# A change to a kernel

A Trainium2 kernel in Tile for eight cores. Each change is traced through the code before it is run; then its result is given, and at the end why.

## The inputs

From the reference program:

~~~python
kernel_name = 'mk_prb_d1_jaxref_r4_21e582'
~~~

The reference program's inputs, by name, type and shape, before any split over the cores:

~~~text
L0_attn_x: bfloat16 [4, 1024, 256]
L0_attn_Wq: bfloat16 [256, 256]
L0_attn_bq: bfloat16 [256]
L0_attn_Wk: bfloat16 [256, 256]
L0_attn_bk: bfloat16 [256]
L0_attn_Wv: bfloat16 [256, 256]
L0_attn_bv: bfloat16 [256]
L0_attn_Wo: bfloat16 [256, 256]
L0_attn_bo: bfloat16 [256]
L0_ffn_Wr: bfloat16 [256, 8]
L0_ffn_W1: bfloat16 [8, 256, 1024]
L0_ffn_b1: bfloat16 [8, 1024]
L0_ffn_W2: bfloat16 [8, 1024, 256]
L0_ffn_b2: bfloat16 [8, 256]
~~~

## The kernel

This version passes the check below.

~~~python
from collections import deque
import numpy as np
import ml_dtypes
from contextlib import ExitStack
from concourse import mybir
import concourse.bass as bass
F32 = mybir.dt.float32
BF = mybir.dt.bfloat16
I32 = mybir.dt.int32
U32 = mybir.dt.uint32
ACT = mybir.ActivationFunctionType
ALU = mybir.AluOpType
AX = mybir.AxisListType
ET = mybir.EngineType
GROUPS = [list(range(8))]
ALL8 = ("core_a", "core_b", "hbm")
GELU_AT = 47
N_A = 56
BOUND = (70.0 * 16.0) ** 2
def input_shard_spec():
    return {
        "L0_ffn_W1": (ALL8, None, None),
        "L0_ffn_b1": (ALL8, None),
        "L0_ffn_W2": (ALL8, None, None),
        "L0_ffn_b2": (ALL8, None),
    }
def _constants():
    b = ml_dtypes.bfloat16
    p = np.arange(128)
    ident = np.eye(128)
    upper = (p[:, None] < p[None, :]).astype(np.float32)
    iota = np.broadcast_to(p[None, :], (128, 128))
    perm = np.zeros((2, 128, 128))
    for a in range(2):
        for j in range(4):
            for i in range(16):
                perm[a, (2 * j + a) * 16 + i, 32 * j + i] = 1.0
    m = np.arange(32)
    blk = (p[:, None] // 16 == m[None, :] // 4).astype(np.float32)
    col = np.broadcast_to(np.arange(32)[None, :], (128, 32))
    row = np.broadcast_to(p[:, None], (128, 32))
    cb = np.concatenate([ident, upper, iota, perm[0], perm[1], blk, col, row], axis=1)
    cf = np.zeros((128, 96), np.float32)
    par = (p % 32) // 16
    quad = p // 32
    for a in range(2):
        cf[:, a] = par == a
        cf[:, 2 + a] = (par != a) & (p % 16 < 2)
        for s in range(2):
            cf[:, 4 + 2 * a + s] = (par == a) & (quad % 2 == s)
        for s in range(4):
            cf[:, 8 + 4 * a + s] = (par == a) & (quad == s)
    for k in range(5):
        cf[:, 16 + 7 * k:23 + 7 * k] = np.arange(1, 8)[None, :] * 2.0 ** (12 - 3 * k)
    inv = 1.0 / 10000.0 ** (np.arange(0, 16, 2, dtype=np.float32) / np.float32(16))
    fr = np.arange(1024, dtype=np.float32)[:, None] * inv[None, :]
    fr = np.repeat(fr, 2, axis=1).T
    cos = np.cos(fr)
    sin = np.sin(fr)
    sin[0::2] *= -1.0
    rope = np.stack([cos, sin], axis=1)
    rope = np.concatenate([rope, rope[:, :, :512]], axis=2)
    rope = np.tile(rope, (8, 1, 1))
    return cb.astype(b), cf, rope.astype(b)
def kernel(tc, ins, outs):
    nc = tc.nc
    V, S, P, T, D = nc.vector, nc.scalar, nc.gpsimd, nc.tensor, nc.sync
    x_all = ins["L0_attn_x"][:, :, :].flatten_outer_dims()
    cb_np, cf_np, rope_np = _constants()
    cb_d = nc.inline_tensor(cb_np, name="k_cb")
    cf_d = nc.inline_tensor(cf_np, name="k_cf")
    rope_d = nc.inline_tensor(rope_np, name="k_rope")
    pid = D.partition_id()
    half = pid % 2
    NOSYNC = mybir.DependencyInfo(mybir.DependencyClass.NoSync, mybir.DependencyReason.DATA)
    with ExitStack() as es:
        sb = es.enter_context(tc.sbuf_pool(name="sb", bufs=1))
        wk = es.enter_context(tc.sbuf_pool(name="wk", bufs=3))
        nmp = es.enter_context(tc.sbuf_pool(name="nm", bufs=1))
        pp = es.enter_context(tc.sbuf_pool(name="pp", bufs=8))
        dr = es.enter_context(tc.tile_pool(name="dr", bufs=1, space=bass.MemoryType.DRAM))
        psS = es.enter_context(tc.psum_pool(name="psS", bufs=2))
        psA = es.enter_context(tc.psum_pool(name="psA", bufs=1))
        psM = es.enter_context(tc.psum_pool(name="psM", bufs=2))
        psC = es.enter_context(tc.psum_pool(name="psC", bufs=1))
        x8 = sb.tile([128, 8, 256], BF, name="x8")
        cb = sb.tile([128, 768], BF, name="cb")
        ident, upper, iota = cb[:, 0:128], cb[:, 128:256], cb[:, 256:384]
        perm = [cb[:, 384:512], cb[:, 512:640]]
        blk = cb[:, 640:672]
        wr = sb.tile([128, 2, 8], BF, name="wr")
        W = {nm: sb.tile([128, 2, 256], BF, name="w_" + nm) for nm in ("Wq", "Wk", "Wv")}
        WS = {nm: sb.tile([128, 2, 256], BF, name="ws_" + nm) for nm in ("Wq", "Wk")}
        brow = sb.tile([3, 256], BF, name="brow")
        brs = sb.tile([3, 256], BF, name="brs")
        rope = sb.tile([128, 2, 1024], BF, name="rope")
        cf = sb.tile([128, 96], F32, name="cf")
        bos = sb.tile([1, 2, 256], BF, name="bos")
        wo = sb.tile([128, 2, 256], BF, name="wo")
        w1 = sb.tile([128, 2, 1024], BF, name="w1")
        w2 = sb.tile([128, 8, 256], BF, name="w2")
        b1h = sb.tile([128, 8], BF, name="b1h")
        mhalf = sb.tile([128, 4], F32, name="mhalf")
        ones = sb.tile([128, 128], BF, name="ones")
        mv = sb.tile([128, 8, 2], F32, name="mv")
        rstd = sb.tile([128, 8], F32, name="rstd")
        nmr = sb.tile([128, 8], F32, name="nmr")
        xn = sb.tile([128, 8, 256], BF, name="xn")
        xnT = sb.tile([128, 2, 1024], BF, name="xnT")
        xT = sb.tile([128, 2, 512], BF, name="xT")
        warm = sb.tile([128, 2], F32, name="warm")
        bc = sb.tile([128, 2, 6], F32, name="bc")
        bvs = sb.tile([128, 2], BF, name="bvs")
        a2a_i = sb.tile([128, 8, 12], F32, name="a2a_i")
        a2a_o = sb.tile([128, 8, 12], F32, name="a2a_o")
        pay = sb.tile([128, 32, 7], BF, name="pay")
        one64 = sb.tile([128, 64], F32, name="one64")
        vv = sb.tile([128, 8, 16, 32], BF, name="vv")
        dense = dr.tile([4096, 256], BF, name="dense")
        z = sb.tile([128, 2048], BF, name="z")
        mxc = sb.tile([128, 2], F32, name="mxc")
        def wload(eng, tile, nm):
            eng.dma_start(out=tile[:], in_=ins[nm][:, :].rearrange("(c p) n -> p c n", p=128))
        def swap_pairs(copy, dst, src):
            a = src.rearrange("p (n two) -> p n two", two=2)
            o = dst.rearrange("p (n two) -> p n two", two=2)
            for i in range(2):
                copy(o[:, :, i], a[:, :, 1 - i])
        def flat(t):
            return t[:].rearrange("p c n -> p (c n)")
        def bn(t):
            st = wk.tile([128, 6], F32, name="st")
            V.bn_stats(st[:], x8[:, t, :])
            return st
        def aggr(t, st):
            V.bn_aggr(mv[:, t, :], st[:])
        def inv_std(hh):
            ve = wk.tile([128, 4], F32, name="ve")
            sl = slice(4 * hh, 4 * hh + 4)
            V.tensor_scalar(ve[:], mv[:, sl, 1], 1e-5, None, op0=ALU.add)
            P.tensor_tensor(rstd[:, sl], ve[:], mhalf[:], op=ALU.pow)
        def stats(hh):
            ts = range(4 * hh, 4 * hh + 4)
            prev = None
            for t in ts:
                st = bn(t)
                if prev is not None:
                    aggr(t - 1, prev)
                prev = st
            aggr(4 * hh + 3, prev)
            inv_std(hh)
        def neg_mean(hh, eng):
            sl = slice(4 * hh, 4 * hh + 4)
            if eng is V:
                V.scalar_tensor_tensor(nmr[:, sl], in0=mv[:, sl, 0], scalar=-1.0, in1=rstd[:, sl], op0=ALU.mult, op1=ALU.mult)
            else:
                P.tensor_tensor(nmr[:, sl], mv[:, sl, 0], rstd[:, sl], op=ALU.mult)
                P.tensor_scalar(nmr[:, sl], nmr[:, sl], -1.0, None, op0=ALU.mult)
        def xnorm(t, eng):
            eng.tensor_scalar(xn[:, t, :], x8[:, t, :], rstd[:, t:t + 1], nmr[:, t:t + 1], op0=ALU.mult, op1=ALU.add)
        def transposes(pool, tag, src, t0, copies):
            pt = pool.tile([128, 2, 512], BF, name=tag)
            for t in range(4):
                for c in range(2):
                    T.transpose(pt[:, c, 128 * t:128 * t + 128], src[:, t0 + t, 128 * c:128 * c + 128], ident)
            for c, copy in enumerate(copies):
                copy(c, pt)
        order = es.enter_context(ExitStack())
        order.enter_context(tc.manual_schedule(engines={ET.DVE, ET.Pool, ET.Activation, ET.SP}))
        if True:
            S.dma_start(out=cb[:, 0:736], in_=cb_d[:, :])
            D.dma_start(out=x8[:, 0:4, :], in_=x_all[bass.ds(pid * 512, 512), :].rearrange("(t p) d -> p t d", p=128))
            S.dma_start(out=wr[:], in_=ins["L0_ffn_Wr"][:, :].rearrange("(c p) e -> p c e", p=128))
            wload(S, W["Wq"], "L0_attn_Wq")
            wload(S, W["Wk"], "L0_attn_Wk")
            for i, nm in enumerate(("bq", "bk", "bv")):
                D.dma_start(out=brow[i:i + 1, :], in_=ins["L0_attn_" + nm][:].rearrange("(o n) -> o n", o=1))
            V.memset(warm[:], 0.0)
            P.memset(mhalf[:], -0.5)
            P.memset(ones[:], 1.0)
            P.memset(mxc[:], 0.0)
            P.memset(one64[:], 1.0)
            P.memset(z[:], 0.0)
            P.memset(vv[:, :, :, 16:32], 1.0)
            S.activation(warm[:, 0:1], warm[:, 1:2], ACT.Exp)
            D.dma_start(out=rope[:], in_=rope_d[:, :, bass.ds(half * 512, 1024)])
            D.dma_start(out=cf[:], in_=cf_d[:, :])
            D.dma_start(out=x8[:, 4:8, :], in_=x_all[bass.ds((pid // 2) * 1024 + (1 - half) * 512, 512), :].rearrange("(t p) d -> p t d", p=128))
            wload(D, W["Wv"], "L0_attn_Wv")
            D.dma_start(out=b1h[:], in_=ins["L0_ffn_b1"][0, :].rearrange("(p c) -> p c", p=128))
            D.dma_start(out=bos[:, 0, :], in_=ins["L0_attn_bo"][:].rearrange("(o n) -> o n", o=1))
            D.dma_start(out=bos[:, 1, :], in_=ins["L0_ffn_b2"][:, :])
            wload(D, wo, "L0_attn_Wo")
            D.dma_start(out=w1[:], in_=ins["L0_ffn_W1"][0, :, :].rearrange("(c p) n -> p c n", p=128))
            D.dma_start(out=w2[:], in_=ins["L0_ffn_W2"][0, :, :].rearrange("(p c) n -> p c n", p=128))
            swap_pairs(P.tensor_copy, brs[:], brow[:])
            transposes(psS, "s", x8, 0, [lambda c, pt: S.copy(xT[:], pt[:])])
            stats(0)
            swap_pairs(S.copy, flat(WS["Wq"]), flat(W["Wq"]))
            lg = psC.tile([128, 5, 8], F32, name="c")
            for t in range(4):
                for c in range(2):
                    T.matmul(lg[:, t, :], lhsT=xT[:, c, 128 * t:128 * t + 128], rhs=wr[:, c, :], start=(c == 0), stop=(c == 1))
            for c in range(2):
                T.matmul(lg[:, 4, :], lhsT=ones[:], rhs=wr[:, c, :], start=(c == 0), stop=(c == 1))
            bps = psM.tile([128, 2, 6], F32, name="m")
            for t in range(2):
                T.matmul(bps[:, t, 0:3], lhsT=brow[:, 128 * t:128 * t + 128], rhs=ident[0:3, 0:3], start=True, stop=True)
                T.matmul(bps[:, t, 3:6], lhsT=brs[:, 128 * t:128 * t + 128], rhs=ident[0:3, 0:3], start=True, stop=True)
            b48 = [128, 4, 8]
            b84 = [128, 8, 4]
            csum = wk.tile([128, 1, 8], F32, name="csum")
            lo = sb.tile([128, 4, 8], F32, name="lo")
            mx = wk.tile([128, 4], F32, name="mx")
            sm = wk.tile([128, 4], F32, name="sm")
            rc = wk.tile([128, 4], F32, name="rc")
            ex = sb.tile([128, 4, 8], F32, name="ex")
            V.tensor_copy(csum[:], lg[:, 4:5, :])
            V.tensor_tensor(lo[:], csum[:].to_broadcast(b48), mv[:, 0:4, 0:1].to_broadcast(b48), op=ALU.mult)
            V.tensor_tensor(lo[:], lg[:, 0:4, :], lo[:], op=ALU.subtract)
            neg_mean(0, V)
            V.tensor_tensor(lo[:], lo[:], rstd[:, 0:4].unsqueeze(2).to_broadcast(b48), op=ALU.mult)
            P.tensor_copy(a2a_i[:, :, 4:8], rstd[:, 0:4].unsqueeze(1).to_broadcast(b84))
            P.tensor_copy(a2a_i[:, :, 8:12], nmr[:, 0:4].unsqueeze(1).to_broadcast(b84))
            xnorm(0, V)
            V.tensor_reduce(mx[:], lo[:], axis=AX.X, op=ALU.max)
            xnorm(1, V)
            V.tensor_tensor(lo[:], lo[:], mx[:].unsqueeze(2).to_broadcast(b48), op=ALU.subtract)
            S.activation(ex[:], lo[:], ACT.Exp)
            xnorm(2, V)
            xnorm(3, V)
            V.tensor_reduce(sm[:], ex[:], axis=AX.X, op=ALU.add)
            S.copy(bc[:], bps[:])
            swap_pairs(S.copy, flat(WS["Wk"]), flat(W["Wk"]))
            V.reciprocal(rc[:], sm[:])
            V.tensor_tensor(a2a_i[:, :, 0:4].rearrange("p e t -> p t e"), ex[:], rc[:].unsqueeze(2).to_broadcast(b48), op=ALU.mult)
            transposes(psS, "s", xn, 0, [lambda c, pt: S.copy(xnT[:, 0, 0:512], pt[:, 0, :]), lambda c, pt: V.tensor_copy(xnT[:, 1, 0:512], pt[:, 1, :])])
            with tc.collective(replica_groups=GROUPS, shared_outs=[a2a_o[:]], sems=1) as cc:
                (r,) = cc.sems
                inc = cc.remote_dma_broadcast_einops(a2a_o[:], a2a_i[:], remote_sem=r, rearrange="R p S f -> S p R f")
                cc.wait_inc(r, inc, acquire=[a2a_o[:]])
            stats(1)
            neg_mean(1, P)
            for t in range(4, 8):
                xnorm(t, P)
            for i in range(4):
                D.dma_start(out=dense[:].rearrange("(p q) d -> p (q d)", p=128)[:, i * 2048:(i + 1) * 2048], in_=z[:])
        def ns(g, qb):
            return 4 if g % 2 == 0 and qb == 0 else 2
        kg = [sb.tile([128, 1024], BF, name="kg%d" % g) for g in range(4)]
        qs = [sb.tile([128, ns(g, 0), 512], BF, name="qs%d" % g) for g in range(4)]
        qf = [sb.tile([128, 512], BF, name="qf%d" % t) for t in range(2)]
        kf = [sb.tile([128, 1024], BF, name="kf%d" % t) for t in range(2)]
        tt = {}
        def proj(nm, t, sl, pool, act=False):
            n = sl.stop - sl.start
            if pool is psS:
                pab = psS.tile([128, 2, 512], F32, name="s")
                pa, pb = pab[:, 0, 0:n], pab[:, 1, 0:n]
            elif n == 256:
                pab = psM.tile([128, 2, 256], F32, name="m")
                pa, pb = pab[:, 0, :], pab[:, 1, :]
            else:
                pa = psM.tile([128, 512], F32, name="m")[:]
                pb = psM.tile([128, 512], F32, name="m")[:]
            for wt, ps in ((W["W" + nm], pa), (WS["W" + nm], pb)):
                for c in range(2):
                    T.matmul(ps, lhsT=wt[:, c, 128 * t:128 * t + 128], rhs=xnT[:, c, sl], start=(c == 0), stop=(c == 1))
            t1 = wk.tile([128, 512], BF, name="t1")[:, 0:n]
            t2 = wk.tile([128, 512], BF, name="t2")[:, 0:n]
            i = "qkv".index(nm)
            tt[nm] = (t1, t2)
            for k, (ps, to) in enumerate(((pa, t1), (pb, t2))):
                bias = bc[:, t, 3 * k + i:3 * k + i + 1]
                if act:
                    S.activation(to, ps, ACT.Identity, bias=bias)
                    V.tensor_tensor(to, to, rope[:, k, sl], op=ALU.mult)
                else:
                    V.scalar_tensor_tensor(to, in0=ps, scalar=bias, in1=rope[:, k, sl], op0=ALU.add, op1=ALU.mult)
                yield
        def kproj(t, hh, pool, eng, act=False):
            sl = slice(512 * hh, 512 * hh + 512)
            yield from proj("k", t, sl, pool, act)
            t1, t2 = tt["k"]
            eng.tensor_tensor(kf[t][:, sl], t1, t2, op=ALU.add)
            for a in range(2):
                eng.tensor_scalar(kg[2 * t + a][:, sl], kf[t][:, sl], cf[:, a:a + 1], cf[:, 2 + a:3 + a], op0=ALU.mult, op1=ALU.add)
        def qproj(t, qb, pool, eng):
            sl = slice(256 * qb, 256 * qb + 256)
            yield from proj("q", t, sl, pool)
            t1, t2 = tt["q"]
            eng.tensor_tensor(qf[t][:, sl], t1, t2, op=ALU.add)
            for a in range(2):
                g = 2 * t + a
                for s in range(ns(g, qb)):
                    c = (8 + 4 * a + s) if ns(g, qb) == 4 else (4 + 2 * a + s)
                    if eng is V:
                        V.tensor_scalar(qs[g][:, s, sl], qf[t][:, sl], cf[:, c:c + 1], None, op0=ALU.mult)
                    else:
                        eng.tensor_scalar(qs[g][:, s, sl], qf[t][:, sl], cf[:, c:c + 1], cf[:, 95:96], op0=ALU.mult, op1=ALU.add)
        def vproj(k2):
            ps = psM.tile([128, 2, 256], F32, name="m")
            for i in range(2):
                for c in range(2):
                    T.matmul(ps[:, i, :], lhsT=xnT[:, c, 128 * (2 * k2 + i):128 * (2 * k2 + i) + 128], rhs=W["Wv"][:, c, :], start=(c == 0), stop=(c == 1))
            V.tensor_copy(vv[:, 2 * k2:2 * k2 + 2, :, 0:16], ps[:].rearrange("p k (h i) -> p k h i", h=16))
            yield
        queue = deque()
        def fill(n=1):
            while n > 0 and queue:
                if next(queue[0][1], queue) is queue:
                    queue.popleft()
                else:
                    n -= 1
        def ensure(*keys):
            while any(k == key for k, _ in queue for key in keys):
                fill()
        def run(g):
            for _ in g:
                pass
        oT = [[sb.tile([128, 2, 256], BF, name="oT%d%d" % (qb, t)) for t in range(2)] for qb in range(2)]
        shuf = [16 + i % 16 for i in range(32)]
        state = {"last": None, "acc": None, "n": 0}
        pend = deque()
        ALLU = [(0, 2 * t + a, kc) for t in range(2) for kc in range(8) for a in range(2)]
        ALLU += [(1, a, kc) for kc in range(8) for a in range(2)]
        ALLU += [(1, 2 + a, kc) for a in range(2) for kc in range(8)]
        def scores(qb, g, kc):
            ensure(("k", g // 2, kc // 4), ("q", g // 2, qb))
            s = psS.tile([128, 4, 256], F32, name="s")
            for b in range(2):
                lo_, hi_ = (0, 128) if ns(g, qb) == 4 else (64 * b, 64 * b + 64)
                sl = slice(2 * b, 2 * b + 2) if ns(g, qb) == 4 else slice(0, 2)
                T.matmul(s[:, 2 * b:2 * b + 2, :], lhsT=kg[g][lo_:hi_, 128 * kc:128 * kc + 128], rhs=qs[g][lo_:hi_, sl, 256 * qb:256 * qb + 256], start=True, stop=True)
            p = pp.tile([128, 4, 256], BF, name="p")
            state["last"] = S.activation(p[:], s[:], ACT.Exp, scale=0.0625)
            pend.append((qb, g, kc, p))
        def pv(redo=False):
            qb, g, kc, p = pend.popleft()
            ensure(("v", kc // 2))
            t, a = g // 2, g % 2
            if a == 0 and kc == 0 and not redo:
                state["acc"] = psA.tile([128, 2, 256], F32, name="acc")
            acc = state["acc"]
            for j in range(4):
                i = T.matmul(acc[32 * j:32 * j + 32, a, :], lhsT=vv[:, kc, 8 * t + 2 * j + a, :], rhs=p[:, j, :], start=(a == 0 and kc == 0), stop=(kc == 7), skip_group_check=True)
                if kc == 0 and a == 0:
                    state[j] = i
                if kc == 0 and a == 1:
                    tc.add_manual_dep(i.ins, state[j].ins.name, NOSYNC, reason="the bank's first write clears its flags")
            if kc == 7 and (qb, t) == (1, 1):
                ensure(*[k for k, _ in queue if k[0] == "n"])
                run(normalise(qb, t, acc, a, a + 1))
            elif kc == 7 and a == 1:
                g = normalise(qb, t, acc, 0, 2)
                if redo:
                    run(g)
                else:
                    ensure(*[k for k, _ in queue if k[0] == "n"])
                    next(g)
                    queue.append((("n", qb, t), g))
        def normalise(qb, t, acc, a0, a1):
            n = 256 * (a1 - a0)
            accs = nmp.tile([128, 512], F32, name="accs")
            rs = nmp.tile([128, 512], F32, name="rs")
            r32 = nmp.tile([128, 512], F32, name="r32")
            src = acc[:, a0:a1, :].rearrange("p a n -> p (a n)")
            if n == 512:
                V.tensor_copy(accs[:, 0:n], src)
                src = accs[:, 0:n]
                yield
            V.stream_shuffle(rs[:, 0:n], src, mask=shuf)
            yield
            for c in range(0, n, 128):
                V.reciprocal(r32[:, c:c + 128], rs[:, c:c + 128])
                yield
            V.tensor_tensor(oT[qb][t][:, a0:a1, :].rearrange("p a n -> p (a n)"), src, r32[:, 0:n], op=ALU.mult)
            yield
        def att(n=1, redo=False):
            for _ in range(n):
                if state["n"] == len(ALLU):
                    return
                scores(*ALLU[state["n"]])
                state["n"] += 1
                if len(pend) >= 4:
                    pv(redo)
                    pv(redo)
        def flush(redo=False):
            while pend:
                pv(redo)
        run(kproj(0, 0, psS, V, act=True))
        run(qproj(0, 0, psS, V))
        att(1)
        transposes(psM, "m", xn, 4, [lambda c, pt: S.copy(xnT[:, :, 512:1024], pt[:])])
        att(1)
        todo = (("v", 0), ("k", 0, 1), ("v", 1), ("q", 1, 0), ("v", 2), ("k", 1, 0), ("v", 3), ("k", 1, 1), ("q", 0, 1), ("q", 1, 1))
        for key in todo:
            if key[0] == "v":
                queue.append((key, vproj(key[1])))
            else:
                queue.append((key, (kproj if key[0] == "k" else qproj)(key[1], key[2], psM, P)))
        sc = sb.tile([128, 8, 4], F32, name="sc")
        V.tensor_copy(sc[:], a2a_o[:, :, 0:4])
        scv = sc[:].rearrange("p r t -> p (r t)")
        hi_i = sb.tile([128, 32], I32, name="hi_i")
        lo_i = sb.tile([128, 32], I32, name="lo_i")
        V.tensor_single_scalar(hi_i[:], scv.bitcast(I32), 15, op=ALU.logical_shift_right)
        V.tensor_single_scalar(lo_i[:], scv.bitcast(I32), 32760, op=ALU.bitwise_and)
        key1 = sb.tile([128, 32], F32, name="key1")
        V.tensor_copy(key1[:], hi_i[:])
        key2 = sb.tile([128, 32], F32, name="key2")
        V.tensor_copy(key2[:], lo_i[:])
        b732 = [128, 7, 32]
        def search(key, name, passes):
            thr = sb.tile([128, 1], F32, name=name)
            V.memset(thr[:], 0.0)
            for k in range(passes):
                st = cf[:, 16 + 7 * k:23 + 7 * k]
                ge = wk.tile(b732, BF, name="ge")
                V.scalar_tensor_tensor(ge[:], in0=key[:].unsqueeze(1).to_broadcast(b732), scalar=thr[:], in1=st.unsqueeze(2).to_broadcast(b732), op0=ALU.subtract, op1=ALU.is_ge)
                cnt = wk.tile([128, 7], BF, name="cnt")
                with nc.allow_low_precision("counts up to 32 are exact in bf16"):
                    V.tensor_reduce(cnt[:], ge[:], axis=AX.X, op=ALU.add)
                tot = psC.tile([128, 7], F32, name="c")
                T.matmul(tot[:], lhsT=ones[:], rhs=cnt[:], start=True, stop=True)
                fill()
                att(1)
                junk = wk.tile([128, 7], F32, name="junk")
                n = wk.tile([128, 1], F32, name="n")
                V.tensor_scalar(junk[:], tot[:], 1023.5, None, op0=ALU.is_ge, op1=ALU.add, accum_out=n[:])
                V.scalar_tensor_tensor(thr[:], in0=n[:], scalar=float(2 ** (12 - 3 * k)), in1=thr[:], op0=ALU.mult, op1=ALU.add)
                att(1)
            return thr
        pay3 = pay[:].rearrange("p (r t) k -> p r t k", r=8)
        P.tensor_copy(pay[:, :, 0], cb[:, 704:736])
        P.tensor_copy(pay[:, :, 1], cb[:, 672:704])
        P.tensor_copy(pay3[:, :, :, 2], a2a_o[:, :, 0:4])
        for k in range(2):
            src = a2a_o[:, :, 4 + 4 * k:8 + 4 * k]
            P.tensor_copy(pay3[:, :, :, 3 + 2 * k], src)
            P.tensor_tensor(pay3[:, :, :, 4 + 2 * k], src, pay3[:, :, :, 3 + 2 * k], op=ALU.subtract)
        h_t = search(key1, "h_t", 5)
        dlt = sb.tile([128, 32], F32, name="dlt")
        V.tensor_scalar(dlt[:], key1[:], h_t[:], 1.0, op0=ALU.subtract, op1=ALU.min)
        V.tensor_scalar(dlt[:], dlt[:], -1.0, 32768.0, op0=ALU.max, op1=ALU.mult)
        V.tensor_tensor(key2[:], key2[:], dlt[:], op=ALU.add)
        l_t = search(key2, "l_t", 4)
        ind = sb.tile([128, 2, 32], BF, name="ind")
        V.tensor_scalar(ind[:, 0, :], key2[:], l_t[:], None, op0=ALU.is_gt)
        V.tensor_scalar(ind[:, 1, :], key2[:], l_t[:], None, op0=ALU.is_equal)
        indf = ind[:].rearrange("p a c -> p (a c)")
        pf = psC.tile([128, 2, 64], F32, name="c")
        T.matmul(pf[:, 0, :], lhsT=upper, rhs=indf, start=True, stop=True)
        T.matmul(pf[:, 1, :], lhsT=ones[:], rhs=indf, start=True, stop=True)
        cs = sb.tile([128, 64], F32, name="cs")
        fill()
        att(2)
        V.tensor_tensor_scan(cs[:], one64[:], pf[:, 1, :], initial=0.0, op0=ALU.mult, op1=ALU.add)
        V.tensor_tensor(cs[:], cs[:], pf[:, 1, :], op=ALU.subtract)
        V.tensor_tensor(cs[:], cs[:], pf[:, 0, :], op=ALU.add)
        V.scalar_tensor_tensor(cs[:], in0=cs[:], scalar=-4096.0, in1=indf, op0=ALU.add, op1=ALU.mult)
        posi = sb.tile([128, 32], I32, name="posi")
        V.scalar_tensor_tensor(posi[:], in0=cs[:, 0:32], scalar=4096.0, in1=cs[:, 32:64], op0=ALU.add, op1=ALU.add)
        pl_i = sb.tile([128, 2, 32], I32, name="pl_i")
        V.tensor_single_scalar(pl_i[:, 0, :], posi[:], 127, op=ALU.bitwise_and)
        V.tensor_single_scalar(pl_i[:, 1, :], posi[:], 7, op=ALU.logical_shift_right)
        fill()
        att(1)
        plf = sb.tile([128, 2, 32], BF, name="plf")
        V.tensor_copy(plf[:], pl_i[:])
        ohh = sb.tile([128, 32, 8], BF, name="ohh")
        V.tensor_tensor(ohh[:], plf[:, 1, :].unsqueeze(2).to_broadcast([128, 32, 8]), iota[:, 0:8].unsqueeze(1).to_broadcast([128, 32, 8]), op=ALU.is_equal)
        rhs = sb.tile([128, 32, 7, 8], BF, name="rhs")
        idp = psC.tile([128, 56], F32, name="c")
        for q in range(4):
            cs8 = slice(8 * q, 8 * q + 8)
            b88 = [128, 8, 7, 8]
            V.tensor_tensor(rhs[:, cs8], pay[:, cs8].unsqueeze(3).to_broadcast(b88), ohh[:, cs8].unsqueeze(2).to_broadcast(b88), op=ALU.mult)
            oh = wk.tile([128, 8, 128], BF, name="oh")
            b8 = [128, 8, 128]
            V.tensor_tensor(oh[:], plf[:, 0, cs8].unsqueeze(2).to_broadcast(b8), iota.unsqueeze(1).to_broadcast(b8), op=ALU.is_equal)
            att(2)
            for i in range(8):
                c = 8 * q + i
                T.matmul(idp[:], lhsT=oh[:, i, :], rhs=rhs[:, c, :, :].rearrange("p k h -> p (k h)"), start=(c == 0), stop=(c == 31))
        ids = sb.tile([128, 7, 8], F32, name="ids")
        V.tensor_copy(ids[:], idp[:].rearrange("p (k h) -> p k h", k=7))
        tok = sb.tile([128, 8], U32, name="tok")
        V.scalar_tensor_tensor(tok[:], in0=ids[:, 1, :], scalar=128.0, in1=ids[:, 0, :], op0=ALU.mult, op1=ALU.add)
        gat = ids[:, 2, :]
        rn = sb.tile([128, 2, 8], F32, name="rn")
        V.tensor_tensor(rn[:], ids[:, 3:7:2, :], ids[:, 4:7:2, :], op=ALU.add)
        xs = [sb.tile([128, 256], BF, name="xs%d" % s) for s in range(8)]
        XT = sb.tile([128, 2, 1024], BF, name="XT")
        for s in range(8):
            P.indirect_dma_start(out=xs[s][:], out_offset=None, in_=x_all, in_offset=bass.IndirectOffsetOnAxis(ap=tok[:, s:s + 1], axis=0))
        P.tensor_copy(bvs[:], bc[:, :, 2])
        b1s = sb.tile([128, 8], F32, name="b1s")
        V.tensor_copy(b1s[:], b1h[:])
        hT = sb.tile([128, 8, 1024], BF, name="hT")
        rsb = sb.tile([128, 8, 4, 256], BF, name="rsb")
        def prep_a(s):
            xg = wk.tile([128, 256], BF, name="xg")
            V.tensor_scalar(xg[:], xs[s][:], rn[:, 0, s:s + 1], rn[:, 1, s:s + 1], op0=ALU.mult, op1=ALU.add)
            pt = psM.tile([128, 2, 128], BF, name="m")
            for c in range(2):
                T.transpose(pt[:, c, :], xg[:, 128 * c:128 * c + 128], ident)
            return pt
        def prep_b(s, pt):
            V.tensor_copy(XT[:, :, 128 * s:128 * s + 128], pt[:])
        resid = sb.tile([128, 4, 256], F32, name="resid")
        cvec = sb.tile([128, 256], F32, name="cvec")
        wog = sb.tile([128, 4, 256], BF, name="wog")
        def residual():
            cps = psM.tile([128, 256], F32, name="m")
            for c in range(2):
                T.matmul(cps[:], lhsT=bvs[:, c:c + 1].to_broadcast([128, 128]), rhs=wo[:, c, :], start=(c == 0), stop=False)
            T.matmul(cps[:], lhsT=ones[0:1, :], rhs=bos[:, 0, :], start=False, stop=True)
            V.tensor_copy(cvec[:], cps[:])
            for t in range(4):
                P.tensor_tensor(resid[:, t, :], cvec[:], x8[:, t, :], op=ALU.add)
            for t in range(2):
                ps = psM.tile([128, 2, 256], F32, name="m")
                for a in range(2):
                    T.matmul(ps[:, a, :], lhsT=perm[a], rhs=wo[:, t, :], start=True, stop=True)
                V.tensor_copy(wog[:, 2 * t:2 * t + 2, :], ps[:])
        def ffn_up():
            prev = state["last"]
            for c in range(8):
                u = psS.tile([128, 1024], F32, name="s")
                for h in range(2):
                    for k in range(2):
                        T.matmul(u[:, 512 * h:512 * h + 512], lhsT=w1[:, k, c:1024:8], rhs=XT[:, k, 512 * h:512 * h + 512], start=(k == 0), stop=(k == 1))
                i = S.activation(hT[:, c, :], u[:], ACT.Gelu, bias=b1s[:, c:c + 1])
                tc.add_manual_dep(i.ins, prev.ins.name, NOSYNC, reason="table order")
                prev = i
            return prev
        scat = []
        def down(s):
            y = psM.tile([128, 256], F32, name="m")
            for c in range(8):
                T.matmul(y[:], lhsT=hT[:, c, 128 * s:128 * s + 128], rhs=w2[:, c, :], start=(c == 0), stop=False)
            T.matmul(y[:], lhsT=ones[0:1, :], rhs=bos[:, 1, :], start=False, stop=True)
            ys = sb.tile([128, 256], BF, name="ys%d" % s)
            V.tensor_scalar(ys[:], y[:], gat[:, s:s + 1], None, op0=ALU.mult)
            i = P.indirect_dma_start(out=dense[:], out_offset=bass.IndirectOffsetOnAxis(ap=tok[:, s:s + 1], axis=0), in_=ys[:], in_offset=None)
            for q in scat:
                tc.declare_no_dep(i.ins, q.ins, reason="slots hold distinct tokens")
            scat.append(i)
        def combine():
            with tc.collective(replica_groups=GROUPS, shared_outs=[rsb[:]], shared_ins=[dense[:]], sems=1) as cc:
                (r,) = cc.sems
                inc = cc.remote_dma_broadcast_einops(rsb[:], dense[:], remote_sem=r, rearrange="R (S t p) n -> S p R t n", sizes=dict(t=4, p=128))
                cc.wait_inc(r, inc, acquire=[rsb[:]])
        fps = {}
        def out_pre(qb):
            ps = psM.tile([128, 2, 256], F32, name="m")
            fps[qb] = ps
            for i in range(2):
                for r in range(8):
                    T.matmul(ps[:, i, :], lhsT=ident, rhs=rsb[:, r, 2 * qb + i, :], start=(i == 0 and r == 0), stop=False, skip_group_check=True)
        of = outs[0][:, :, :].flatten_outer_dims().rearrange("(r t p) d -> p r t d", r=8, t=4, p=128)
        def out_post(qb):
            ps = fps[qb]
            for t in range(2):
                for a in range(2):
                    for i in range(2):
                        T.matmul(ps[:, i, :], lhsT=oT[qb][t][:, a, 128 * i:128 * i + 128], rhs=wog[:, 2 * t + a, :], start=False, stop=(t == 1 and a == 1), skip_group_check=True)
            fin = sb.tile([128, 2, 256], BF, name="fin%d" % qb)
            V.tensor_tensor(fin[:], ps[:], resid[:, 2 * qb:2 * qb + 2, :], op=ALU.add)
            every = sb.tile([128, 8, 512], BF, name="every%d" % qb)
            with tc.collective(replica_groups=GROUPS, shared_outs=[every[:]], sems=1) as cc:
                (r,) = cc.sems
                inc = cc.remote_dma_broadcast_einops(every[:], fin[:].rearrange("p t d -> p (t d)"), remote_sem=r, repeat="R p f -> S p R f")
                cc.wait_inc(r, inc, acquire=[every[:]])
            for r in range(8):
                (D if r % 2 else S).dma_start(out=of[:, r, 2 * qb:2 * qb + 2], in_=every[:, r, :].rearrange("p (t d) -> p t d", t=2))
        fill(3)
        att(2)
        pts = deque()
        for s in range(8):
            pts.append((s, prep_a(s)))
            att(1)
            if len(pts) > 1:
                prep_b(*pts.popleft())
        while pts:
            prep_b(*pts.popleft())
        nk = psM.tile([128, 512], F32, name="m")
        nq = psM.tile([64, 512], F32, name="m")
        for t in range(2):
            for hh in range(2):
                sq = wk.tile([128, 512], BF, name="sq")
                P.tensor_tensor(sq[:], kf[t][:, 512 * hh:512 * hh + 512], kf[t][:, 512 * hh:512 * hh + 512], op=ALU.mult)
                o = 64 * t + 32 * hh
                T.matmul(nk[o:o + 32, :], lhsT=blk, rhs=sq[:], start=True, stop=True)
            sq = wk.tile([128, 512], BF, name="sq")
            P.tensor_tensor(sq[:], qf[t][:], qf[t][:], op=ALU.mult)
            T.matmul(nq[32 * t:32 * t + 32, :], lhsT=blk, rhs=sq[:], start=True, stop=True)
        while state["n"] < GELU_AT:
            att(1)
            fill(1)
        state["glast"] = ffn_up()
        while queue:
            fill()
        V.tensor_reduce(mxc[:, 0:1], nk[:], axis=AX.X, op=ALU.max)
        V.tensor_reduce(mxc[0:64, 1:2], nq[:], axis=AX.X, op=ALU.max)
        mxb = sb.tile([128, 2], BF, name="mxb")
        V.tensor_scalar(mxb[:], mxc[:], 1e18, None, op0=ALU.min)
        mt = psM.tile([1, 2, 128], F32, name="m")
        for i in range(2):
            T.matmul(mt[:, i, :], lhsT=mxb[:, i:i + 1], rhs=ident, start=True, stop=True)
        m2 = sb.tile([1, 2], F32, name="m2")
        V.tensor_reduce(m2[:], mt[:], axis=AX.X, op=ALU.max)
        flag = sb.tile([1, 1], I32, name="flag")
        V.tensor_scalar(flag[:], m2[:, 0:1], m2[:, 1:2], BOUND, op0=ALU.mult, op1=ALU.is_gt)
        for s in range(8):
            att(1)
            if s == 0:
                tc.add_manual_dep(state["last"].ins, state["glast"].ins.name, NOSYNC, reason="table order")
            down(s)
            fill()
        residual()
        combine()
        while state["n"] < N_A:
            att(1)
            fill()
        flush()
        while queue:
            fill()
        fl = nc.values_load(flag[0:1, 0:1], engines=[ET.PE, ET.Activation, ET.DVE], min_val=0, max_val=1)
        order.close()
        with tc.If(fl > 0):
            for g in range(4):
                a = g % 2
                for qt in range(4):
                    m = ns(g, qt // 2)
                    mxr = wk.tile([128, 4], F32, name="mxr")
                    for j in range(4):
                        s = psS.tile([128, 1024], F32, name="s")
                        lo_, hi_ = (0, 128) if m == 4 else (64 * (j // 2), 64 * (j // 2) + 64)
                        for h in range(2):
                            T.matmul(s[:, 512 * h:512 * h + 512], lhsT=qs[g][lo_:hi_, j % m, 128 * qt:128 * qt + 128], rhs=kg[g][lo_:hi_, 512 * h:512 * h + 512], start=True, stop=True)
                        V.tensor_reduce(mxr[:, j:j + 1], s[:], axis=AX.X, op=ALU.max)
                    neg = wk.tile([128, 4, 2], BF, name="neg")
                    V.tensor_scalar(neg[:, :, 0], mxr[:], -1.0, None, op0=ALU.mult)
                    V.scalar_tensor_tensor(neg[:, :, 1], in0=mxr[:], scalar=-1.0, in1=neg[:, :, 0], op0=ALU.mult, op1=ALU.subtract)
                    for s_ in range(m):
                        pad = wk.tile([128, 4, 32], BF, name="pad")
                        V.memset(pad[:], 0.0)
                        o = 16 * (1 - a)
                        V.tensor_copy(pad[:, s_::m, o:o + 2], neg[:, s_::m, :])
                        tr = psM.tile([128, 128], F32, name="m")
                        T.matmul(tr[:], lhsT=pad[:].rearrange("p j i -> p (j i)"), rhs=ident, start=True, stop=True)
                        sl = qs[g][:, s_, 128 * qt:128 * qt + 128]
                        V.tensor_tensor(sl, sl, tr[:], op=ALU.add)
            state["n"] = 0
            att(N_A, redo=True)
            flush(redo=True)
        while state["n"] < len(ALLU):
            att(1)
        out_pre(0)
        out_post(0)
        out_pre(1)
        flush()
        while queue:
            fill()
        out_post(1)
~~~

## The check

Each version is built for the chip and then run in the instruction-level simulator with its race detector on. The run must end, and the outputs must be finite and agree with the reference within bounds. A version can fail by a data race, a semaphore race, a deadlock, NaN or inf, wrong values, a read of memory that it has not written, or a refusal by the build. The simulator fills memory that was never written with NaN and refuses most reads of bytes that still belong to an earlier tile. Tile gives a tile its slot at its first write; tiles of one tag take their slots in the order in which the code first writes them, while other ready work may be reordered; a deadlock over slots is found when the kernel is built.

## Change 1, to the kernel above

~~~diff
--- before.py
+++ after.py
@@ -14,8 +14,7 @@
 ET = mybir.EngineType
 GROUPS = [list(range(8))]
 ALL8 = ("core_a", "core_b", "hbm")
-GELU_AT = 47
-N_A = 56
+N_A = 47
 BOUND = (70.0 * 16.0) ** 2
 def input_shard_spec():
     return {
@@ -492,9 +491,6 @@
         V.tensor_tensor(rn[:], ids[:, 3:7:2, :], ids[:, 4:7:2, :], op=ALU.add)
         xs = [sb.tile([128, 256], BF, name="xs%d" % s) for s in range(8)]
         XT = sb.tile([128, 2, 1024], BF, name="XT")
-        for s in range(8):
-            P.indirect_dma_start(out=xs[s][:], out_offset=None, in_=x_all, in_offset=bass.IndirectOffsetOnAxis(ap=tok[:, s:s + 1], axis=0))
-        P.tensor_copy(bvs[:], bc[:, :, 2])
         b1s = sb.tile([128, 8], F32, name="b1s")
         V.tensor_copy(b1s[:], b1h[:])
         hT = sb.tile([128, 8, 1024], BF, name="hT")
@@ -552,39 +548,22 @@
                 (r,) = cc.sems
                 inc = cc.remote_dma_broadcast_einops(rsb[:], dense[:], remote_sem=r, rearrange="R (S t p) n -> S p R t n", sizes=dict(t=4, p=128))
                 cc.wait_inc(r, inc, acquire=[rsb[:]])
-        fps = {}
-        def out_pre(qb):
-            ps = psM.tile([128, 2, 256], F32, name="m")
-            fps[qb] = ps
-            for i in range(2):
-                for r in range(8):
-                    T.matmul(ps[:, i, :], lhsT=ident, rhs=rsb[:, r, 2 * qb + i, :], start=(i == 0 and r == 0), stop=False, skip_group_check=True)
         of = outs[0][:, :, :].flatten_outer_dims().rearrange("(r t p) d -> p r t d", r=8, t=4, p=128)
-        def out_post(qb):
-            ps = fps[qb]
-            for t in range(2):
-                for a in range(2):
-                    for i in range(2):
-                        T.matmul(ps[:, i, :], lhsT=oT[qb][t][:, a, 128 * i:128 * i + 128], rhs=wog[:, 2 * t + a, :], start=False, stop=(t == 1 and a == 1), skip_group_check=True)
-            fin = sb.tile([128, 2, 256], BF, name="fin%d" % qb)
-            V.tensor_tensor(fin[:], ps[:], resid[:, 2 * qb:2 * qb + 2, :], op=ALU.add)
-            every = sb.tile([128, 8, 512], BF, name="every%d" % qb)
-            with tc.collective(replica_groups=GROUPS, shared_outs=[every[:]], sems=1) as cc:
+        fin = [sb.tile([128, 2, 256], BF, name="fin%d" % qb) for qb in range(2)]
+        every = [sb.tile([128, 8, 512], BF, name="every%d" % qb) for qb in range(2)]
+        def project(ps, qb, t, start, stop):
+            for a in range(2):
+                for i in range(2):
+                    T.matmul(ps[:, i, :], lhsT=oT[qb][t][:, a, 128 * i:128 * i + 128], rhs=wog[:, 2 * t + a, :], start=(start and a == 0 and i == 0), stop=(stop and a == 1), skip_group_check=True)
+        def send(qb):
+            with tc.collective(replica_groups=GROUPS, shared_outs=[every[qb][:]], sems=1) as cc:
                 (r,) = cc.sems
-                inc = cc.remote_dma_broadcast_einops(every[:], fin[:].rearrange("p t d -> p (t d)"), remote_sem=r, repeat="R p f -> S p R f")
-                cc.wait_inc(r, inc, acquire=[every[:]])
+                inc = cc.remote_dma_broadcast_einops(every[qb][:], fin[qb][:].rearrange("p t d -> p (t d)"), remote_sem=r, repeat="R p f -> S p R f")
+                cc.wait_inc(r, inc, acquire=[every[qb][:]])
             for r in range(8):
-                (D if r % 2 else S).dma_start(out=of[:, r, 2 * qb:2 * qb + 2], in_=every[:, r, :].rearrange("p (t d) -> p t d", t=2))
-        fill(3)
-        att(2)
-        pts = deque()
-        for s in range(8):
-            pts.append((s, prep_a(s)))
-            att(1)
-            if len(pts) > 1:
-                prep_b(*pts.popleft())
-        while pts:
-            prep_b(*pts.popleft())
+                (D if r % 2 else S).dma_start(out=of[:, r, 2 * qb:2 * qb + 2], in_=every[qb][:, r, :].rearrange("p (t d) -> p t d", t=2))
+        P.tensor_copy(bvs[:], bc[:, :, 2])
+        ensure(*[k for k, _ in queue if k[0] in "kq"])
         nk = psM.tile([128, 512], F32, name="m")
         nq = psM.tile([64, 512], F32, name="m")
         for t in range(2):
@@ -596,12 +575,9 @@
             sq = wk.tile([128, 512], BF, name="sq")
             P.tensor_tensor(sq[:], qf[t][:], qf[t][:], op=ALU.mult)
             T.matmul(nq[32 * t:32 * t + 32, :], lhsT=blk, rhs=sq[:], start=True, stop=True)
-        while state["n"] < GELU_AT:
-            att(1)
-            fill(1)
-        state["glast"] = ffn_up()
-        while queue:
-            fill()
+        for s in range(8):
+            P.indirect_dma_start(out=xs[s][:], out_offset=None, in_=x_all, in_offset=bass.IndirectOffsetOnAxis(ap=tok[:, s:s + 1], axis=0))
+        fill(2)
         V.tensor_reduce(mxc[:, 0:1], nk[:], axis=AX.X, op=ALU.max)
         V.tensor_reduce(mxc[0:64, 1:2], nq[:], axis=AX.X, op=ALU.max)
         mxb = sb.tile([128, 2], BF, name="mxb")
@@ -613,17 +589,18 @@
         V.tensor_reduce(m2[:], mt[:], axis=AX.X, op=ALU.max)
         flag = sb.tile([1, 1], I32, name="flag")
         V.tensor_scalar(flag[:], m2[:, 0:1], m2[:, 1:2], BOUND, op0=ALU.mult, op1=ALU.is_gt)
+        fill(2)
+        att(2)
+        pts = deque()
         for s in range(8):
+            pts.append((s, prep_a(s)))
             att(1)
-            if s == 0:
-                tc.add_manual_dep(state["last"].ins, state["glast"].ins.name, NOSYNC, reason="table order")
-            down(s)
-            fill()
-        residual()
-        combine()
+            if len(pts) > 1:
+                prep_b(*pts.popleft())
+        while pts:
+            prep_b(*pts.popleft())
         while state["n"] < N_A:
             att(1)
-            fill()
         flush()
         while queue:
             fill()
@@ -656,12 +633,39 @@
             state["n"] = 0
             att(N_A, redo=True)
             flush(redo=True)
-        while state["n"] < len(ALLU):
-            att(1)
-        out_pre(0)
-        out_post(0)
-        out_pre(1)
-        flush()
-        while queue:
-            fill()
-        out_post(1)
+        with tc.manual_schedule(engines={ET.DVE, ET.Pool, ET.Activation, ET.SP}):
+            glast = ffn_up()
+            residual()
+            for s in range(8):
+                att(1)
+                if s == 0:
+                    tc.add_manual_dep(state["last"].ins, glast.ins.name, NOSYNC, reason="table order")
+                down(s)
+                fill()
+            combine()
+            while queue:
+                fill()
+            ps0 = psM.tile([128, 2, 256], F32, name="m")
+            project(ps0, 0, 0, True, False)
+            project(ps0, 0, 1, False, True)
+            V.tensor_tensor(resid[:, 0:2, :], ps0[:], resid[:, 0:2, :], op=ALU.add)
+            while state["n"] < len(ALLU):
+                att(1)
+                fill()
+            ra = sb.tile([128, 4, 2, 256], BF, name="ra")
+            V.tensor_tensor(ra[:], rsb[:, 0:4, 0:2, :], rsb[:, 4:8, 0:2, :], op=ALU.add)
+            V.tensor_tensor(ra[:, 0:2], ra[:, 0:2], ra[:, 2:4], op=ALU.add)
+            V.tensor_tensor(ra[:, 0], ra[:, 0], ra[:, 1], op=ALU.add)
+            V.tensor_tensor(fin[0][:], ra[:, 0], resid[:, 0:2, :], op=ALU.add)
+            send(0)
+            flush()
+            while queue:
+                fill()
+            ps1 = psM.tile([128, 2, 256], F32, name="m")
+            project(ps1, 1, 0, True, False)
+            for i in range(2):
+                for r in range(8):
+                    T.matmul(ps1[:, i, :], lhsT=ident, rhs=rsb[:, r, 2 + i, :], start=False, stop=False, skip_group_check=True)
+            project(ps1, 1, 1, False, True)
+            V.tensor_tensor(fin[1][:], ps1[:], resid[:, 2:4, :], op=ALU.add)
+            send(1)
~~~

### Trace

1. The hunks, in order.
- `GELU_AT` goes and `N_A` becomes 47, which moves the attention split.
- The gathers into `xs` move later on the Pool queue; the `bvs` copy moves down in the code.
- `out_pre`/`out_post` become `project`/`send`. `fin` and `every` become lists.
- `ensure(...)` on k/q keys comes before `nk`, `nq` (psM tag "m").
- `ffn_up` and the fill loop leave; `fill(2)` stands before the `mxc` reductions.
- The `prep_a`/`prep_b` loop moves behind `flag`. `down`, `residual` and `combine` leave the part before the If.
- After the If, a second `manual_schedule` holds `ffn_up`, `residual`, `down`, `combine`, projection, `ra` and both sends.

2. The unit numbering. `ALLU` has 32 units of qb 0. Units 32 to 47 are `(1, a, kc)` with index 32+2kc+a; 48 to 55 are `(1,2,kc)`, 56 to 63 `(1,3,kc)`. With `N_A = 47` the last unit before the If is 46 = (1,0,7), so unit 47 = (1,1,7) remains. Does `flush()` leave `acc` of (1, t=0) half done? Yes, deliberately: `kc == 7 and a == 1` has not occurred, so no normalise reads it, and its a=1 columns lack one addend.

3. Does the redo spoil that partial sum? In the If, `state["n"] = 0` and `att(N_A, redo=True)` replay units 0 to 46. `not redo` stops a new psA tile, so all groups use the current `acc`. Each (a=0, kc=0) matmul has `start` and clears the bits of the 2 KiB bank; the PSUM rules in the Trainium skill say a following write without the flag then overwrites, column by column. The a=1, kc=0 matmul is tied behind it by `tc.add_manual_dep(i.ins, state[j].ins.name, ...)`. `normalise` runs whole for (0,0) and (0,1), rewriting `oT[0]`. The last group is again (1,0) up to kc=7, a=0. Either way `acc` holds the same set of addends, and unit 47 completes it outside with the same `qs`.

4. The Python state after the If: `n` is 47, `pend` and `queue` are empty. In the `down` loop, s=0..7 issue units 47 to 54. At s=3 `pend` has 4 entries and two pv run: unit 47, whose normalise is started with `next(g)` (`V.tensor_copy(accs...)`) and queued, then unit 48, which takes a new psA tile. psA has one slot; the old tile's last reader is that copy, already issued on DVE, because `src = accs` afterwards. The slot frees.

5. Units 55 and 56 used to be separated by the If; now they run on. Unit 55's pv runs `normalise(1,1,acc,0,1)`, which reads the bank directly, while a=1 matmuls follow into the other columns. A same-bank PE write and DVE read would collide by the Trainium skill's PSUM page, but both go through one tile, where same-bank pairs of two engines are serialised. The a=1 matmuls carry no `start`, so no a=0 bits are cleared. No conflict remains.

6. psM tag "m", two slots. Can a projection want a slot while `nk` and `nq` hold both? The queue is FIFO and `("q",1,1)` is last of `todo`; `ensure` drains until no k or q key is left, so every v item ahead of it is gone too. `fill(2)` can then only step normalise, which uses no psM. `mt` follows the reductions of `nk` and `nq`. The prep loop holds pt(0), pt(1), then `prep_b(0)` precedes pt(2); at s=7 pt(6) is copied after pt(7) is made, and both are drained before the If. After it, `cps`, two `ps`, eight `y`, `ps0`, `ps1` each have their V reader in code before the second next tile. No cycle.

7. Moved reads. `nk` reads `kf` and `nq` reads all of `qf`: written by the ensured projections, and qb 0 earlier. `xs` is gathered before `prep_a`; `tok` and `rn` precede. `bvs` is written before `residual`. `XT` is complete before the If. `wog` and `resid` come from `residual`, before `project`. `oT[0][1]` was normalised by `flush` and `while queue` before the If; `oT[1][0]` is multiplied out when `while queue` drains, before `project(ps1, 1, 0...)`. `rsb` is acquired in `combine` before `ra`.

8. `ffn_up` takes `prev = state["last"]`, now an exp inside the If. Is an edge from outside to an instruction inside acceptable? With the former `N_A = 56`, unit 48's replay put `state[j]` inside the If and unit 56 outside named it, the same kind of NOSYNC edge. It orders code only; nothing waits at run time. `glast` then orders the first exp after the last Gelu, agreeing with manual Activation order.

9. The flags in `project`. Only a=0, i=0 has `start`; i=1 must come after it on PE, which is not under manual order. Both write one bank of one PSUM tile, where Tile gives two TensorE instructions queue order in the order of the code, so i=1 stays behind i=0. In `ps1` the `ident` matmuls need only `rsb`, which may be ready earlier; they write the very columns `project(ps1, 1, 0, True, False)` writes, so the overlapping write order puts them behind. Columns i=0 and i=1 each start with a project write. The sums are complete: two t, two a, eight r.

10. `ra` shapes: `rsb[:, 0:4, 0:2, :]` is [128,4,2,256], equal to `ra`. The folds 4→2→1 write exactly over their first input, all operands starting at partition 0. `fin[0]` gets `ra[:, 0]` plus `resid`, into which `ps0` was added with one PSUM operand. bf16 rounding of three adds is near the rounding of the bf16 output itself; such adds already make `kf`. `ra` costs 4 KiB; the tiles sum to about 205,500 bytes of about 208 KiB, more than 5 KiB clear.

11. Deadlock across engines or cores? DVE waits at `ra` for `rsb`; `combine` needs the scatters, which need `ys`, all earlier on DVE. After `send(0)` Activation has only output DMAs left, and the flushed pv need PE and DVE. Every core emits collectives in the same order, outside the If, so a core that redoes is merely late. The second `manual_schedule` opens after `order.close()`, so the two do not nest.

12. Weighing: no certain fault appears. The riskiest access is the `acc` bank left open over the If and finished by unit 47; it is closed by `if a == 0 and kc == 0 and not redo`, which keeps one tile, and by the replay to exactly 47. A lesser risk is the edge to an exp inside the If and the start order in `project`. The forecast is a pass.

Verdict before the run: it passes the check (chance of passing: 77 in 100).

### Result

The version passed the check.

## Why change 1 passed

A near version read memory that it had not written, or went out of bounds:

~~~text
concourse.bass_interp.WorkerFailure: Worker process crashed during simulation: 1 (exit code 1), 2 (exit code 1), 3 (exit code 1), 4 (exit code 1), 5 (exit code 1), 6 (exit code 1), 7 (exit code 1), 8 (exit code 1)
Worker 1 raised RuntimeError: Attempt to read data for sbuf tensor qf1_307 (id: 66) accessed memory that's partially uninitialized
(The other workers' errors are in this exception's `raised`, and on stderr.)
~~~

From that version to this one:

~~~diff
--- before.py
+++ after.py
@@ -564,4 +564,5 @@
                 (D if r % 2 else S).dma_start(out=of[:, r, 2 * qb:2 * qb + 2], in_=every[qb][:, r, :].rearrange("p (t d) -> p t d", t=2))
         P.tensor_copy(bvs[:], bc[:, :, 2])
+        ensure(*[k for k, _ in queue if k[0] in "kq"])
         nk = psM.tile([128, 512], F32, name="m")
         nq = psM.tile([64, 512], F32, name="m")
~~~

The place most easily broken is `P.tensor_tensor(sq[:], qf[t][:], qf[t][:], op=ALU.mult)`. It reads all 512 columns of `qf[1]`, and columns 256 to 511 are written only by queue item `("q", 1, 1)`, the last in `todo`.

No `scores` call asks for that item before unit 48. In the changed code 31 units are issued before this read: 2, then 18 in the nine search passes, 2, 1 and 8.

Before the change, `fill(3)`, `att(2)` and eight `att(1)` came first, bringing the count to 41. Stepping the queue by hand, `fill(3)` finds `("q", 1, 1)` at its first yield and runs it to its end, with the write to `qf[1]`; that protected the read. The pv of unit 31 then ran `ensure(*[k for k, _ in queue if k[0] == "n"])`, which drains the normalise item queued behind `("q", 1, 1)` and would have forced it out in any case. The change removed `fill(3)` and moved that pv behind the read.

The added `ensure(*[k for k, _ in queue if k[0] in "kq"])` runs the queue until no k or q item is left. The near version differs only by that line, and its message names `qf1` as partially uninitialized; the unwritten half is the qb 1 columns, since unit 16 has already asked for `("q", 1, 0)`, which writes the other half.

The rule comes from the code and the message: a dependency exists only on a write already traced, so a read traced before its writer finds unwritten bytes.

On a chip. No chip run of this version is shown, and a pass in the simulator leaves that open.

The trace in hindsight. The forecast was right. Step 7 decided it: `nk` reads `kf`, `nq` reads all of `qf`, "written by the ensured projections"; step 6 had shown that the FIFO queue is drained through `("q", 1, 1)`. No step's conclusion is found false; one detail of step 7 is off, since `flush` takes no part in normalising `oT[0][1]`: the pv of unit 31 starts it in the prep loop, after unit 33, and `while queue` finishes it. Recounted: 31 units before `nq`, unit 47 = (1,1,7), units 47 to 54 in the `down` loop, and about 205,000 bytes before padding. Step 12 ranked the open `acc` bank as riskiest and left the `qf` read out. Step 8 rested partly on how the scheduler treats an edge into the If; the result settles that the check accepts it. Whether the run took the If arm is not shown.

To carry over. When code that steps a deferred work queue is moved past a reader, count which queue items have been issued by that read and find the line that forces the last writer out, over every column the read covers.
